# Two graph-convolution passes over gathered edges, then a softmax attention step

A Trainium2 kernel in raw Bass, and a series of changes to it. Each change is traced through the code, then its result is given.

The kernel first normalises and projects node rows tile by tile into `tab1`, and builds node degrees and `dinv`. Two passes over the edges follow: Pool gathers source rows into the ring `G`, PE multiplies them by one-hot windows in `sel` into the two PSUM tiles `agg`, and DVE adds each window into `acc` at its base. Two iterations behind, finished node tiles are consumed: PE spreads `dinv` through `diag` and `pD`, DVE scales, ACT and PE apply the dense layers, and SP stores rows into `tab2` or into `xtab` and `ltab`. A flag computed from the edge list selects a slow edge-by-edge branch when an edge falls outside its window. Counting semaphores order the engines, and an attention phase over gathered rows ends the program.

## The inputs

The reference program's inputs, by name, type and shape:

~~~text
x: float32 [12500, 256]
src: int32 [200000]
dst: int32 [200000]
L0_gnn_W_pre: float32 [256, 256]
L0_gnn_b_pre: float32 [256]
L0_gnn_W1: float32 [256, 256]
L0_gnn_b1: float32 [256]
L0_gnn_W2: float32 [256, 256]
L0_gnn_b2: float32 [256]
L0_gnn_W_post: float32 [256, 256]
L0_gnn_b_post: float32 [256]
L1_gnn_weight: float32 [256, 256]
L1_gnn_attn_l: float32 [4, 64]
L1_gnn_attn_r: float32 [4, 64]
~~~

## The kernel

This version passes the check below. Parts that the changes do not touch are left out, as marked.

~~~python
import concourse.bass as bass
from concourse import mybir
from contextlib import ExitStack
F32 = mybir.dt.float32
BF16 = mybir.dt.bfloat16
I32 = mybir.dt.int32
ALU = mybir.AluOpType
ACT = mybir.ActivationFunctionType
AX = mybir.AxisListType
P = 128
CPG = 4
WIN = 48
HALF = 2
GPI = 2 * HALF
CPH = CPG * HALF
CPI = 2 * CPH
RING = 4
LAG = 2
FB = 7
EPS = 1e-5
SLOPE = 0.01
def ceil(a, b):
    return -(-a // b)
def build_gnn(nc, x, src, dst, W_pre, b_pre, W1, b1, W2, b2, W_post, b_post, weight, attn_l,
              attn_r, out):
    N, D = x.shape
    E = src.shape[0]
    HEADS, DH = attn_l.shape
    KH = D // P
    TILES = ceil(N, P)
    LAST = N - (TILES - 1) * P
    NP = TILES * P
    ITERS = ceil(E, CPI * P)
    CHUNKS = ITERS * CPI
    GROUPS = ITERS * GPI
    FULL = E // P
    REST = E % P
    RAW = ceil(CHUNKS, P)
    XW = D + HEADS
    BATCHES = TILES // FB
    assert TILES % (2 * FB) == 0 and ITERS == TILES and KH == 2 and HEADS * DH == D
    assert RAW * P >= CHUNKS and GROUPS <= 512 and ITERS % 2 == 0 and LAG == 2
    tab1 = nc.dram_tensor("tab1", (NP, D), F32).ap()
    tab2 = nc.dram_tensor("tab2", (NP, D), F32).ap()
    xtab = nc.dram_tensor("xtab", (NP, XW), F32).ap()
    ltab = nc.dram_tensor("ltab", (NP, HEADS), F32).ap()
    dscr = nc.dram_tensor("dscr", (TILES, P), F32).ap()
    dst_row = dst.rearrange("(a e) -> a e", a=1)
    with ExitStack() as ctx:
        def sb(name, shape, dt=F32):
            return ctx.enter_context(nc.sbuf_tensor(name, shape, dt))
        def sem(name):
            return ctx.enter_context(nc.semaphore(name))
        acc = sb("acc", [P, KH, NP])
        accf = acc[:, :, :].rearrange("p h n -> p (h n)")
        idx = sb("idx", [P, CHUNKS + CPI], I32)
        fdst = sb("fdst", [P, TILES], I32)
        rel = sb("rel", [P, CHUNKS + CPI])
        base_i = sb("base_i", [1, GROUPS], I32)
        base_bc = sb("base_bc", [P, GROUPS])
        iota = sb("iota", [P, P])
        ident = sb("ident", [P, P])
        ones = sb("ones", [P, P])
        ones_b = sb("ones_b", [P, P], BF16)
        dinv = sb("dinv", [P, TILES + 1])
        G = sb("G", [P, RING * CPH, D])
        sel = sb("sel", [P, RING * CPH, WIN])
        selb = sel[:, 0:CPI // 2, :].bitcast(BF16).rearrange("p (j) w -> p (j w)")\
            .rearrange("p (j w) -> p j w", w=WIN)
        stage = sb("stage", [P, RING * CPH], I32)
        Wc = sb("Wc", [P, KH, D])
        W2s = sb("W2s", [P, KH, D])
        Wp = sb("Wp", [P, KH, D])
        Wx = sb("Wx", [P, KH, D + 2 * HEADS])
        bc_bc = sb("bc_bc", [P, D])
        bp_bc = sb("bp_bc", [P, D])
        b1c = sb("b1c", [P, KH])
        b2c = sb("b2c", [P, KH])
        xin = sb("xin", [P, 2, FB, D])
        h = sb("h", [P, 2, D])
        hT = sb("hT", [P, 2, KH, P])
        tsb = sb("tsb", [P, 2, D])
# ... lines 83 to 89 left out
        rs = sb("rs", [P, 2, 4, FB])
        drs = accf[:, 0:3 * TILES].rearrange("p (a t) -> p a t", a=3)
        degr = accf[0:TILES, 4 * TILES:4 * TILES + P]
        nrm = sb("nrm", [P, 2, 2, FB])
# ... lines 94 to 103 left out
        RW = RAW * P
# ... lines 105 to 123 left out
        agg = [ctx.enter_context(nc.psum_tensor(f"agg{i}", [P, 512], F32)) for i in range(2)]
        pD = ctx.enter_context(nc.psum_tensor("pD", [P, 512], F32))
        pA = [ctx.enter_context(nc.psum_tensor(f"pA{i}", [P, 512], F32)) for i in range(2)]
        pT = [ctx.enter_context(nc.psum_tensor(f"pT{i}", [P, 512], F32)) for i in range(2)]
        pX = ctx.enter_context(nc.psum_tensor("pX", [P, 512], F32))
# ... lines 129 to 173 left out
        g_add = sem("g_add")
        c_diag = sem("c_diag")
        c_dbc = sem("c_dbc")
        c_tmp = sem("c_tmp")
# ... lines 178 to 181 left out
        c1_acc = sem("c1_acc")
        c1_w = sem("c1_w")
        c2_x = sem("c2_x")
        c2_x1 = sem("c2_x1")
# ... lines 186 to 192 left out
        c2_xo = sem("c2_xo")
        c2_w = sem("c2_w")
        c2_dve = sem("c2_dve")
        w_idx = sem("w_idx")
# ... lines 197 to 208 left out
        f_dve = sem("f_dve")
        s_passed = {e: sem(f"s_passed_{e}") for e in ("pool", "dve")}
        block = ctx.enter_context(nc.Block())
        def hold(eng, name, signal, value):
            eng.wait_ge(signal, value)
            eng.sem_inc(s_passed[name], 1)
        def cols(t):
            return bass.ds(t * P, P)
        def staged(c, s):
            return c * (ITERS // 2 + (s < 2)) + 1
        def iterations(eng, body):
            for r in range(2):
                body(r, r, False)
            with eng.Fori(1, ITERS // 2) as u:
                for r in range(2):
                    body(u * 2 + r, r, True, u)
        @block.sync
        def _(sp):
# ... lines 227 to 247 left out
            def load_batch(n, b, tiles):
                sp.dma_start(xin[:, b, 0:tiles, :],
                             x[bass.ds(n * (FB * P), tiles * P), :].rearrange("(t p) d -> p t d", p=P))\
                  .then_inc(p_x[b], 16)
            def store_batch(n, b):
                sp.dma_start(tab1[bass.ds(n * (FB * P), FB * P), :].rearrange("(t p) d -> p t d", p=P),
                             tab[:, b, :, :]).then_inc(p_w[b], 16)
# ... lines 255 to 260 left out
            def sequence(i, loads):
                for b in range(2):
                    sp.wait_ge(p_h, i * (2 * FB) + FB * (b + 1))
                    if loads[b]:
                        load_batch(i * 2 + 2 + b, b, loads[b])
                    sp.wait_ge(p_tab, i * (2 * FB) + FB * (b + 1))
                    store_batch(i * 2 + b, b)
            SEQS = BATCHES // 2
# ... lines 269 to 273 left out
            with sp.Fori(0, TILES) as t:
                sp.wait_ge(c1_tab, t + 1)
                sp.dma_start(tab2[cols(t), :], tab[:, 0, 0, :]).then_inc(c1_w, 16)
            sp.dma_start(xin[:, 0, 0, :], x[0:P, :]).then_inc(c2_x, 16)
            def store_x(t):
                sp.wait_ge(c2_xo, t + 1)
                sp.dma_start(xtab[cols(t), :], xo[:, 0:XW]).then_inc(c2_w, 16)
                sp.dma_start(ltab[cols(t), :], xo[:, XW:XW + HEADS]).then_inc(c2_w, 16)
            with sp.Fori(0, TILES - 2) as t:
                sp.wait_ge(c2_x1, t + 1)
# ... lines 284 to 290 left out
            def store_out(b, q, tiles):
                sp.dma_start(out[bass.ds(b * FB * P, tiles * P), :].rearrange("(t p) d -> p t d", p=P),
                             ob[:, q, 0:tiles, :]).then_inc(f_out[q], 16)
# ... lines 294 to 305 left out
        def _(pool):
            pool.memset(ones[:, :], 1.0)
            pool.memset(ones_b[:, :], 1.0)
            pool.memset(ident[:, :], 0.0).then_inc(s_const, 1)
            pool.iota(iota[:, :], [[1, P]], base=0, channel_multiplier=0,
                      allow_small_or_imprecise_dtypes=True).then_inc(s_const, 1)
            pool.wait_ge(s_const, 2)
            pool.affine_select(out=ident[:, :], in_=ident[:, :], compare_op=ALU.not_equal, fill=1.0,
                               base=0, pattern=[[-1, P]], channel_multiplier=1).then_inc(s_const, 1)
            pool.iota(gchk[:, 1, :].rearrange("p (i g) -> p i g", g=GPI), [[P, ITERS], [0, GPI]],
                      base=(1 - LAG) * P, channel_multiplier=0,
                      allow_small_or_imprecise_dtypes=True).then_inc(s_gate, 1)
            def gather(to, table, index):
                return pool.indirect_dma_start(out=to, out_offset=None, in_=table,
                                               in_offset=bass.IndirectOffsetOnAxis(ap=index, axis=0))
            pool.wait_ge(s_flag, 1)
            bad = pool.value_load(flag_i[0:1, 0:1], min_val=0, max_val=1)
            for q in range(2):
                pool.wait_ge(p_w[q], 16 * (BATCHES // 2))
            with pool.If(bad == 0):
                for c, table in enumerate((tab1, tab2)):
                    if c:
                        pool.wait_ge(c1_w, 16 * TILES)
                    with pool.Fori(0, ITERS // 2) as u:
                        for s in range(RING):
                            hold(pool, "pool", g_idx[s], u + staged(c, s))
                            for j in range(CPH * s, CPH * (s + 1)):
                                gather(G[:, j, :], table, stage[:, j:j + 1]).then_inc(g_in[s], 16)
            with pool.Else():
                for c, table in enumerate((tab1, tab2)):
                    if c:
                        pool.wait_ge(c1_w, 16 * TILES)
                    with pool.Fori(0, FULL + (REST > 0)) as k:
                        hold(pool, "pool", w_idx, k + (c * (FULL + (REST > 0)) + 1))
                        gather(G[:, 0, :], table, stage[:, 0:1]).then_inc(w_in, 16)
            pool.wait_ge(c2_w, 32 * TILES)
            with pool.Fori(0, BATCHES // 2) as j:
                for q in range(2):
                    hold(pool, "pool", f_idx[q], j + 1)
                    for t in range(FB):
                        gather(xg[:, q, t, :], xtab, fst[:, q, 0, t:t + 1]).then_inc(f_in[q], 16)
                        gather(lg[:, q, t, :], ltab, fst[:, q, 1, t:t + 1]).then_inc(f_in[q], 16)
        @block.scalar
        def _(act):
            def relu_ln(o, i, b, m):
                return act.activation(o, i, ACT.Relu, bias=nrm[:, b, 1, m:m + 1], scale=nrm[:, b, 0, m:m + 1])
            def root(b, n, var, sd, at):
                act.wait_ge(var, at)
                act.activation(rs[:, b, 1, 0:n], rs[:, b, 0, 0:n], ACT.Sqrt).then_inc(sd, 1)
            root(0, FB, p_var, p_sd, 1)
            act.wait_ge(s_degc, 1)
            act.activation(drs[:, 1, :], drs[:, 0, :], ACT.Sqrt).then_inc(s_droot, 1)
            def sequence(i, first, last):
                done = i * (2 * FB)
                for m in range(2 * FB + 2):
                    if m == 5:
                        root(1, FB, p_var, p_sd, i * 2 + 2)
                    if m < 2 * FB:
                        if m % FB == 0:
                            act.wait_ge(p_ln, i * 2 + m // FB + 1)
                        relu_ln(h[:, m % 2, :], xin[:, m // FB, m % FB, :], m // FB, m % FB).then_inc(p_h, 1)
                    if 1 <= m <= 2 * FB:
                        act.wait_ge(p_hT, done + m)
                        act.copy(hT[:, (m - 1) % 2, :, :].rearrange("p k n -> p (k n)"),
                                 pT[(m - 1) % 2][:, 0:D]).then_inc(p_hTc, 1)
                    if m >= 2:
                        n = m - 2
                        if n % FB == 0 and not first:
                            act.wait_ge(p_w[n // FB], 16 * i)
                        act.wait_ge(p_t, done + n + 1)
                        act.activation(tab[:, n // FB, n % FB, :], tsb[:, n % 2, :], ACT.Copy,
                                       scale=dinv[:, bass.ds(i * (2 * FB) + n, 1)]).then_inc(p_tab, 1)
                    if m == 2 * FB - 1 and not last:
                        root(0, FB, p_var, p_sd, i * 2 + 3)
            sequence(0, True, False)
            with act.Fori(1, BATCHES // 2 - 1) as i:
                sequence(i, False, False)
            sequence(BATCHES // 2 - 1, False, True)
            for b in range(2):
                act.wait_ge(p_w[b], 16 * (BATCHES // 2))
            act.wait_ge(s_bload, 48)
            act.wait_ge(s_flag, 1)
            def tile_relu(c, t):
                T = t + c * TILES
                b = b2c if c else b1c
                act.wait_ge(c_tmp, T + 1)
                act.activation(z[:, 0, :], tmp[:, 0, :], ACT.Relu, bias=b[:, 0:1])
                act.activation(z[:, 1, :], tmp[:, 1, :], ACT.Relu, bias=b[:, 1:2]).then_inc(c_z, 1)
            def tile_rest(c, t):
                T = t + c * TILES
                if c == 0:
                    act.wait_ge(c1_w, t * 16)
                    act.wait_ge(c_a, T + 1)
                    act.activation(tab[:, 0, 0, :], pA[0][:, 0:D], ACT.Copy,
                                   scale=dinv[:, bass.ds(t, 1)]).then_inc(c1_tab, 1)
                    act.wait_ge(c1_tT, t + 1)
                    act.copy(acc[:, :, cols(t)], pT[0][:, 0:D].rearrange("p (k n) -> p k n", k=KH))\
                       .then_inc(c1_acc, 1)
                else:
                    root(0, 1, c2_var, c2_sd, t + 1)
                    act.wait_ge(c2_ln, t + 1)
                    relu_ln(h[:, 0, :].rearrange("p (k n) -> p k n", k=KH), acc[:, :, cols(t)], 0, 0)\
                        .then_inc(c2_h, 1)
                    act.wait_ge(c2_hT, t + 1)
                    act.copy(hT[:, 0, :, :].rearrange("p k n -> p (k n)"), pT[0][:, 0:D]).then_inc(c2_hTc, 1)
                    act.wait_ge(c2_w, t * 32)
                    act.wait_ge(c2_px, t + 1)
                    act.copy(xo[:, :], pX[:, 0:D + 2 * HEADS]).then_inc(c2_xo, 1)
            bad = act.value_load(flag_i[0:1, 0:1], min_val=0, max_val=1)
            with act.If(bad == 0):
                for c in range(2):
                    def put(i, r):
                        for q in range(2):
                            n = 2 * r + q
                            act.copy(stage[:, CPH * n:CPH * (n + 1)],
                                     idx[:, bass.ds(i * CPI + q * CPH, CPH)]).then_inc(g_idx[n], 1)
                    def iteration(i, r, consuming, u=0):
                        if consuming:
                            tile_relu(c, i - LAG)
                        if consuming or c or r:
                            act.wait_ge(g_agg, i * GPI + c * GROUPS)
                        put(i + 1, 1 - r)
                        if consuming:
                            tile_rest(c, i - LAG)
                    if c:
                        act.wait_ge(g_agg, GROUPS)
# ... lines 432 to 436 left out
            with act.Else():
                for c in range(2):
                    C = FULL + (REST > 0)
# ... lines 440 to 446 left out
            def put_f(b, q):
                act.copy(fst[:, q, 0, :], fdst[:, bass.ds(b * FB, FB)])
                act.copy(fst[:, q, 1, :], idx[:, bass.ds(b * FB, FB)]).then_inc(f_idx[q], 1)
            put_f(0, 0)
            put_f(1, 1)
            def exps(j, q):
                act.wait_ge(f_sh, 2 * j + q + 1)
                act.activation(sm[:, 3, :, :], sm[:, 2, :, :], ACT.Exp).then_inc(f_e, 1)
# ... lines 455 to 462 left out
        def _(pe):
            def transposes(to, of, last):
                for k in range(KH):
                    ins = pe.transpose(to[:, k * P:(k + 1) * P], of(k), ident[:, :])
                ins.then_inc(last, 1)
            def dense(to, lhsT, w, last):
                n = w.shape[-1]
                for k in range(KH):
                    ins = pe.matmul(to[:, 0:n], lhsT(k), w[:, k, :], start=(k == 0), stop=(k == KH - 1))
                ins.then_inc(last, 1)
# ... lines 473 to 507 left out
            with pe.If(bad == 0):
                with pe.Fori(0, ITERS) as i:
                    for g in range(GPI):
# ... lines 511 to 513 left out
                        for j in range(CPG):
                            ins = pe.matmul(agg[g % 2][:, 0:WIN], ones_b[:, :], selb[:, g * CPG + j, :],
                                            start=(j == 0), stop=(j == CPG - 1))
                        ins.then_inc(d_agg, 1)
            pe.wait_ge(s_din, 16)
            pe.transpose(pX[:, 0:TILES], degr, ident[0:TILES, 0:TILES]).then_inc(s_degT, 1)
            def sequence(i):
                done = i * (2 * FB)
                for m in range(2 * FB + 2):
                    if m < 2 * FB:
                        pe.wait_ge(p_h, done + m + 1)
                        transposes(pT[m % 2], lambda k: h[:, m % 2, k * P:(k + 1) * P], p_hT)
                    if 1 <= m <= 2 * FB:
                        q = (m - 1) % 2
                        pe.wait_ge(p_hTc, done + m)
                        dense(pA[q], lambda k: hT[:, q, k, :], Wc[:, :, :], p_a)
                    if m >= 2:
                        n = m - 2
                        pe.wait_ge(p_tab, done + n + 1)
                        transposes(agg[n % 2], lambda k: tab[:, n // FB, n % FB, k * P:(k + 1) * P], p_tT)
            pe.wait_ge(s_wcc, 1)
            with pe.Fori(0, BATCHES // 2) as i:
                sequence(i)
            pe.wait_ge(p_acc, TILES)
            def spread(c, t):
                pe.wait_ge(c_diag, t + (c * (TILES + 1) + 1))
                pe.matmul(pD[:, 0:P], ones[:, :], diag[:, :], start=True, stop=True).then_inc(c_dbc, 1)
            def project(c, t):
                pe.wait_ge(c_z, t + (c * TILES + 1))
                dense(pA[0], lambda k: z[:, k, :], (Wp if c else W2s)[:, :, :], c_a)
            def turn(c, t):
                if c == 0:
                    pe.wait_ge(c1_tab, t + 1)
                    transposes(pT[0], lambda k: tab[:, 0, 0, k * P:(k + 1) * P], c1_tT)
                else:
                    pe.wait_ge(c2_h, t + 1)
                    transposes(pT[0], lambda k: h[:, 0, k * P:(k + 1) * P], c2_hT)
            def attention(c, t):
                if c:
                    pe.wait_ge(c2_hTc, t + 1)
                    dense(pX, lambda k: hT[:, 0, k, :], Wx[:, :, :], c2_px)
            def consume(c, t):
                for step in (spread, project, turn, attention):
                    step(c, t)
            def group(c, i, r, g, u):
# ... lines 559 to 564 left out
                for k in range(KH):
                    for j in range(first, first + CPG):
                        ins = pe.matmul(agg[g % 2][:, k * WIN:(k + 1) * WIN],
                                        G[:, j, k * P:(k + 1) * P], sel[:, j, :],
                                        start=(j == first), stop=(j == first + CPG - 1))
# ... lines 570 to 573 left out
                    def iteration(i, r, consuming, u=0):
                        for g in range(GPI + 1):
                            if consuming and g in order:
                                order[g](c, i - LAG)
                            if g < GPI:
                                group(c, i, r, g, u)
# ... lines 580 to 582 left out
            with pe.Else():
                for c in range(2):
                    C = FULL + (REST > 0)
# ... lines 586 to 591 left out
        def _(dve):
            class Chain:
                def __init__(self, sem, at=0):
                    self.sem, self.at = sem, at
                def __call__(self, ins, more=0, apart=False):
                    self.at += 1
                    ins.then_inc(self.sem, 1)
                    if apart:
                        hold(dve, "dve", self.sem, self.at + more)
                    else:
                        dve.wait_ge(self.sem, self.at + more)
            link = Chain(s_dve)
            dve.memset(raw_s, 0)
            dve.memset(raw_d, 0).then_inc(s_pad, 1)
# ... lines 606 to 619 left out
            dve.wait_ge(s_based, 1)
            link(dve.tensor_scalar(base_bc[:, :], pX[:, 0:GROUPS], float(NP - WIN), None, ALU.min))
            link(dve.tensor_copy(base_i[0:1, :], base_bc[0:1, :]))
            relv = rel[:, 0:CHUNKS].rearrange("p (g j) -> p g j", j=CPG)
            link(dve.tensor_tensor(relv, dstT[:, 0:CHUNKS].rearrange("p (g j) -> p g j", j=CPG),
                                   base_bc[:, :].unsqueeze(2).to_broadcast([P, GROUPS, CPG]), ALU.subtract))
            link(dve.tensor_scalar(chk[:, 0, :], rel[:, 0:CHUNKS], 0.0, None, ALU.is_lt))
            link(dve.tensor_scalar(chk[:, 1, :], rel[:, 0:CHUNKS], float(WIN - 1), None, ALU.is_gt))
            link(dve.tensor_tensor(chk[:, 0, :], chk[:, 0, :], chk[:, 1, :], ALU.add))
            if CHUNKS > FULL + (REST > 0):
                link(dve.memset(chk[:, 0, FULL + (REST > 0):], 0.0))
            if REST:
                assert REST % 32 == 0
                link(dve.memset(chk[REST:P, 0, FULL:FULL + 1], 0.0))
            link(dve.tensor_reduce(fsum[:, 0:1], chk[:, 0, :], axis=AX.X, op=ALU.add))
            dve.wait_ge(s_gate, 1)
            link(dve.tensor_tensor(gchk[:, 0, :], base_bc[:, :], gchk[:, 1, :], ALU.is_lt))
            link(dve.tensor_reduce(fsum[:, 1:2], gchk[:, 0, 0:ceil(E, CPG * P)], axis=AX.X, op=ALU.add))
            dve.tensor_tensor(fsum[:, 4:5], fsum[:, 0:1], fsum[:, 1:2], ALU.add).then_inc(s_viol, 1)
            dve.wait_ge(s_vsum, 1)
            dve.tensor_scalar(flag_i[0:1, 0:1], pX[0:1, 0:1], 0.0, None, ALU.is_gt).then_inc(s_flag, 1)
            link(dve.memset(rel[:, FULL + (REST > 0):], -1.0))
            if REST:
                link(dve.memset(rel[REST:P, FULL:FULL + 1], -1.0))
            dve.wait_ge(s_wT, 1)
            for k in range(KH):
# ... lines 646 to 651 left out
            for k in range(KH):
                for a in range(2):
                    ins = dve.tensor_tensor(prod[:, k, a, :], Wx[:, k, 0:D], attn[:, a, :], ALU.mult)
            link(ins)
            for k in range(KH):
                for a in range(2):
# ... lines 658 to 662 left out
            dve.wait_ge(s_wcc, 1)
            link(dve.memset(deg, 1.0))
            dve.wait_ge(s_flag, 1)
            bad = dve.value_load(flag_i[0:1, 0:1], min_val=0, max_val=1)
            def polish(to, r, v, t, step):
                step(dve.tensor_tensor(t, r, r, ALU.mult))
                step(dve.tensor_tensor(t, t, v, ALU.mult))
                step(dve.tensor_scalar(t, t, -0.5, 1.5, ALU.mult, ALU.add))
                step(dve.tensor_tensor(to, r, t, ALU.mult))
            def variance(b, n, var):
                dve.tensor_scalar(rs[:, b, 0, 0:n], mv[:, b, 0:n, 1], EPS, None, ALU.add).then_inc(var, 1)
            def rstd(b, n, sd, at, link, last):
                dve.wait_ge(sd, at)
                link(dve.reciprocal(rs[:, b, 2, 0:n], rs[:, b, 1, 0:n]))
                polish(nrm[:, b, 0, 0:n], rs[:, b, 2, 0:n], rs[:, b, 0, 0:n], rs[:, b, 3, 0:n], link)
                dve.scalar_tensor_tensor(out=nrm[:, b, 1, 0:n], in0=mv[:, b, 0:n, 0], scalar=-1.0,
                                         in1=nrm[:, b, 0, 0:n], op0=ALU.mult, op1=ALU.mult).then_inc(last, 1)
            def moments(b, tiles, of, chain, more):
                for m in tiles:
                    for k in range(KH):
                        ins = dve.bn_stats(stats[:, m, k, :], of(m, k))
                chain(ins, more, apart=True)
                for m in tiles:
                    ins = dve.bn_aggr(mv[:, b, m, :], stats[:, m, :, :])
                return ins
            def of_batch(b):
                return lambda m, k: xin[:, b, m, k * P:(k + 1) * P]
            PAIRS = [range(m, min(m + 2, FB)) for m in range(0, FB, 2)]
# ... lines 691 to 698 left out
            def select(to, i, s, q, last):
                dve.tensor_tensor(to[:, s * CPH:(s + 1) * CPH, :],
                                  rel[:, bass.ds(i * CPI + q * CPH, CPH)].unsqueeze(2).to_broadcast([P, CPH, WIN]),
                                  iota[:, 0:WIN].unsqueeze(1).to_broadcast([P, CPH, WIN]),
                                  ALU.is_equal).then_inc(last, 1)
            def windows(g, n):
                _, values = nc.values_load_multi_w_load_instructions(
                    base_i[0:1, bass.ds(g, n)], engines=[mybir.EngineType.DVE], min_val=0,
                    max_val=NP - WIN, skip_runtime_bounds_check_because="bases are node numbers, held at NP - WIN")
                return values
            with dve.If(bad == 0):
                select(selb, 0, 0, 0, d_sel[0])
                select(selb, 0, 1, 1, d_sel[1])
                dve.sem_inc(d_add, 2)
                with dve.Fori(0, ITERS) as i:
                    at = windows(i * GPI, GPI)
                    for g in range(GPI):
                        b = at[g]
                        dve.wait_ge(d_agg, i * GPI + (g + 1))
                        dve.wait_ge(d_add, i * GPI + (g + 2))
                        dve.tensor_tensor(acc[:, 1, bass.ds(b, WIN)], acc[:, 1, bass.ds(b, WIN)],
                                          agg[g % 2][:, 0:WIN], ALU.add).then_inc(d_add, 1)
                        if g % HALF == HALF - 1:
                            select(selb, i + 1, g // HALF, g // HALF, d_sel[g // HALF])
                dve.wait_ge(d_add, GROUPS + 2)
            with dve.Else():
                with dve.Fori(0, E) as e:
                    n = dve.value_load(dst_row[0:1, bass.ds(e, 1)], min_val=0, max_val=N - 1)
                    dve.tensor_scalar(acc[:, 1, bass.ds(n, 1)], acc[:, 1, bass.ds(n, 1)], 1.0, None, ALU.add)\
                       .then_inc(w_deg, 1)
                    dve.wait_ge(w_deg, e + 1)
            dve.sem_inc(s_deg, 1)
            dve.wait_ge(s_degT, 1)
            dve.tensor_copy(drs[:, 0, :], pX[:, 0:TILES]).then_inc(s_degc, 1)
            dve.wait_ge(s_droot, 1)
            dve.memset(dinv[:, TILES:], 0.0)
            link(dve.reciprocal(drs[:, 1, :], drs[:, 1, :]))
            polish(dinv[:, 0:TILES], drs[:, 1, :], drs[:, 0, :], drs[:, 2, :], link)
            def sequence(i, last):
                done = i * (2 * FB)
                chain = Chain(p_dve)
                more = i * 20 + 10
                for m in range(2 * FB + 2):
                    if 1 <= m <= 2 * FB:
                        q = (m - 1) % 2
                        dve.wait_ge(p_a, done + m)
                        dve.tensor_tensor(tsb[:, q, :], pA[q][:, 0:D], bc_bc[:, :], ALU.add).then_inc(p_t, 1)
                    if m >= 2:
                        n = m - 2
                        dve.wait_ge(p_tT, done + n + 1)
                        dve.tensor_copy(acc[:, :, cols(done + n)],
                                        agg[n % 2][:, 0:D].rearrange("p (k n) -> p k n", k=KH)).then_inc(p_acc, 1)
                    for b, at in ((1, 0), (0, 9)):
                        if b == 0 and last:
                            continue
                        if m == at:
                            dve.wait_ge(p_x[b], 16 * i + (16 if b else 32) + (16 if b and last else 0))
                        if at <= m < at + len(PAIRS):
                            ins = moments(b, PAIRS[m - at], of_batch(b), chain, more)
                            if m == at + len(PAIRS) - 1:
                                chain(ins, more)
                                variance(b, FB, p_var)
                        if m == (5 if b else 2 * FB):
                            rstd(b, FB, p_sd, i * 2 + (2 if b else 3), lambda x: chain(x, more), p_ln)
                assert chain.at == (10 if last else 20)
            with dve.Fori(0, BATCHES // 2 - 1) as i:
                sequence(i, False)
            sequence(BATCHES // 2 - 1, True)
            dve.wait_ge(p_acc, TILES)
            def diagonal(t):
                dve.tensor_scalar(diag[:, :], ident[:, :], dinv[:, bass.ds(t, 1)], None, ALU.mult)\
                   .then_inc(c_diag, 1)
            def scaled(c, t):
                T = t + c * TILES
                dve.wait_ge(c_dbc, T + 1)
                dve.tensor_tensor(tmp[:, :, :], acc[:, :, cols(t)],
                                  pD[:, 0:P].unsqueeze(1).to_broadcast([P, KH, P]), ALU.mult).then_inc(c_tmp, 1)
                diagonal(t + 1)
            def residual(c, t):
                T = t + c * TILES
                if c:
                    chain = Chain(c2_dve)
                    more = t * 9
                    dve.wait_ge(c2_x, 16 * t + 16)
                    chain(dve.tensor_tensor(tsb[:, 0, :], xin[:, 0, 0, :], bp_bc[:, :], ALU.add), more)
                    dve.wait_ge(c_a, T + 1)
                    chain(dve.tensor_tensor(acc[:, :, cols(t)],
                                            pA[0][:, 0:D].rearrange("p (k n) -> p k n", k=KH),
                                            tsb[:, 0, :].rearrange("p (k n) -> p k n", k=KH), ALU.add), more)
                    dve.sem_inc(c2_x1, 1)
                    chain(moments(0, range(1), lambda m, k: acc[:, k, cols(t)], chain, more), more)
                    variance(0, 1, c2_var)
                    rstd(0, 1, c2_sd, t + 1, lambda x: chain(x, more), c2_ln)
                    assert chain.at == 9
            with dve.If(bad == 0):
                dve.sem_inc(g_add, 2)
                for c in range(2):
                    if c:
                        dve.wait_ge(c1_acc, TILES)
                        dve.wait_ge(c_diag, TILES + 1)
                    diagonal(0)
                    for q in range(2):
                        select(sel, 0, q, q, g_sel[q])
                    def iteration(i, r, consuming, u=0):
                        if consuming:
                            dve.wait_ge(g_add, i * GPI + (c * GROUPS + 2))
                            scaled(c, i - LAG)
                        at = windows(i * GPI, GPI)
                        for g in range(GPI):
                            if g % HALF == 0:
                                s = 2 * (1 - r) + g // HALF
                                select(sel, i + 1, s, g // HALF, g_sel[s])
                            n = i * GPI + (c * GROUPS + g)
                            dve.wait_ge(g_agg, n + 1)
                            dve.wait_ge(g_add, n + 2)
                            dve.tensor_tensor(acc[:, :, bass.ds(at[g], WIN)], acc[:, :, bass.ds(at[g], WIN)],
                                              agg[g % 2][:, 0:KH * WIN].rearrange("p (k n) -> p k n", k=KH),
                                              ALU.add).then_inc(g_add, 1)
                            if consuming and g == 1:
                                residual(c, i - LAG)
                    iterations(dve, iteration)
                    dve.wait_ge(g_add, (c + 1) * GROUPS + 2)
                    with dve.Fori(TILES - LAG, TILES) as t:
                        scaled(c, t)
                        residual(c, t)
            with dve.Else():
                C = FULL + (REST > 0)
                for c in range(2):
                    if c:
                        dve.wait_ge(c1_acc, TILES)
                        dve.wait_ge(c_diag, TILES + 1)
                    def edges(k, n):
                        dve.wait_ge(w_T, k + (c * C + 1))
                        dve.tensor_copy(tmp[:, :, :], pT[0][:, 0:D].rearrange("p (k n) -> p k n", k=KH))\
                           .then_inc(w_c, 1)
                        hold(dve, "dve", w_c, k + (c * C + 1))
                        with dve.Fori(0, n) as j:
                            d = dve.value_load(dst_row[0:1, bass.ds(k * P + j, 1)], min_val=0, max_val=N - 1)
                            dve.tensor_tensor(acc[:, :, bass.ds(d, 1)], acc[:, :, bass.ds(d, 1)],
                                              tmp[:, :, bass.ds(j, 1)], ALU.add).then_inc(w_add, 1)
                            dve.wait_ge(w_add, k * P + j + (c * E + 1))
                        dve.sem_inc(w_done, 1)
                    with dve.Fori(0, FULL) as k:
                        edges(k, P)
                    if REST:
                        edges(FULL, REST)
                    diagonal(0)
                    with dve.Fori(0, TILES) as t:
                        scaled(c, t)
                        residual(c, t)
            def attend(j, first):
                chain = Chain(f_dve)
                more = j * 16
                for q in range(2):
                    b = 2 * j + q
                    dve.wait_ge(f_in[q], j * (32 * FB) + 32 * FB)
                    chain(dve.tensor_tensor(sm[:, 0, :, :], xg[:, q, :, D:XW], lg[:, q, :, :], ALU.add), more)
                    chain(dve.scalar_tensor_tensor(out=sm[:, 1, :, :], in0=sm[:, 0, :, :], scalar=SLOPE,
                                                   in1=sm[:, 0, :, :], op0=ALU.mult, op1=ALU.max), more)
                    chain(dve.tensor_reduce(sr[:, 0, :], sm[:, 1, :, :], axis=AX.X, op=ALU.max), more)
                    dve.tensor_tensor(sm[:, 2, :, :], sm[:, 1, :, :],
                                      sr[:, 0, :].unsqueeze(2).to_broadcast([P, FB, HEADS]), ALU.subtract)\
                       .then_inc(f_sh, 1)
                    dve.wait_ge(f_e, 2 * j + q + 1)
# ... lines 863 to 885 left out
_INS = ["x", "src", "dst", "L0_gnn_W_pre", "L0_gnn_b_pre", "L0_gnn_W1", "L0_gnn_b1", "L0_gnn_W2",
        "L0_gnn_b2", "L0_gnn_W_post", "L0_gnn_b_post", "L1_gnn_weight", "L1_gnn_attn_l",
        "L1_gnn_attn_r"]
def kernel(**inputs):
# ... lines 890 to 895 left out
    for name in _INS:
        a = _np.ascontiguousarray(inputs[name])
        arrays[f"in_{name}_dram"] = a
        args.append(nc.dram_tensor(f"in_{name}_dram", a.shape, _mybir.dt.from_np(a.dtype), kind="ExternalInput").ap())
    args.append(nc.dram_tensor("out_0_dram", inputs["x"].shape, F32, kind="ExternalOutput").ap())
# ... lines 901 to 904 left out
~~~

## The check

Each version is built for the chip and then run in the instruction-level simulator with its race detector on. The run must end, and the outputs must be finite and agree with the reference within bounds. A version can fail by a data race (a PSUM bank conflict among them), a semaphore race, a deadlock, NaN or inf, wrong values, a read of memory that it has not written, or a refusal by the build. The simulator fills memory that was never written with NaN and refuses most reads of bytes that still belong to an earlier tile.

## Change 1, to the kernel above

~~~diff
--- before.py
+++ after.py
@@ -394,13 +394,13 @@
             def tile_rest(c, t):
                 T = t + c * TILES
                 if c == 0:
-                    act.wait_ge(c1_w, t * 16)
                     act.wait_ge(c_a, T + 1)
                     act.activation(tab[:, 0, 0, :], pA[0][:, 0:D], ACT.Copy,
                                    scale=dinv[:, bass.ds(t, 1)]).then_inc(c1_tab, 1)
                     act.wait_ge(c1_tT, t + 1)
                     act.copy(acc[:, :, cols(t)], pT[0][:, 0:D].rearrange("p (k n) -> p k n", k=KH))\
                        .then_inc(c1_acc, 1)
+                    act.wait_ge(c1_w, 16 * t + 16)
                 else:
                     root(0, 1, c2_var, c2_sd, t + 1)
                     act.wait_ge(c2_ln, t + 1)
~~~

In the first-pass branch of `tile_rest`, the wait on `c1_w` moves from the top of tile `t` to its end, and its value becomes `16 * t + 16`. Two things are to be checked: whether the store of tile `t` into `tab2` can complete without anything that ACT does after the wait, and whether `tab[:, 0, 0, :]` is rewritten only after the previous tile's store has read it.

ACT's `act.activation(tab[:, 0, 0, :], pA[0][:, 0:D], ACT.Copy, ...)` raises `c1_tab` to `t + 1` before the moved wait. On SP, iteration t of `sp.Fori(0, TILES)` waits for `c1_tab` to reach `t + 1` and issues the store, which adds 16 to `c1_w`. Between the two, ACT waits for `c1_tT`, raised by `turn` on PE, and `turn` itself waits for `c1_tab` at `t + 1`. After stores 0 to t the count is 16 * (t + 1), the value that ACT now waits for. Neither the store nor the transpose needs a later ACT instruction, so no circle closes.

Tile `t + 1` writes `tab[:, 0, 0, :]` in a later call of `tile_rest`, behind tile t's wait. At that point `t + 1` stores were issued and all their increments have arrived, so store t has read its source. The other reader, `turn`, is covered by `act.wait_ge(c1_tT, t + 1)`. Tile 0 needed no `c1_w` wait, since the old value there was 0; earlier batch stores from `tab` are closed by `act.wait_ge(p_w[b], 16 * (BATCHES // 2))`.

Verdict: it passes the check.

Result: the version passed the check.

## Change 2, to the kernel above

~~~diff
--- before.py
+++ after.py
@@ -826,7 +826,6 @@
                 for c in range(2):
                     if c:
                         dve.wait_ge(c1_acc, TILES)
-                        dve.wait_ge(c_diag, TILES + 1)
                     def edges(k, n):
                         dve.wait_ge(w_T, k + (c * C + 1))
                         dve.tensor_copy(tmp[:, :, :], pT[0][:, 0:D].rearrange("p (k n) -> p k n", k=KH))\
~~~

In the `Else` branch of the DVE program, the second pass no longer waits for `c_diag` to reach `TILES + 1` before `edges`. Two things are to be checked: whether `diagonal(0)` of the second pass writes `diag` only after the first pass's `diagonal(TILES)` has finished, and whether `spread` of the second pass's first tile still reads the `diag` written for it.

The first pass raises `c_diag` TILES + 1 times: once by `diagonal(0)` and once in each of TILES calls of `scaled`. The last of these, `diagonal(TILES)`, and the second pass's `diagonal(0)` are both DVE instructions, and all of the second pass's `edges` stands between them. Each `edges` copies `pT[0]` into `tmp`, and `hold(dve, "dve", w_c, ...)` stops DVE until that copy has completed; each edge's add has its own wait on `w_add`. The Trainium skill's page "VectorE: DVE Perf Modes" reports that a semaphore or one intervening DVE op removes the stale data that it measured in a same-engine read after a write. The waits on `w_c` and `w_add` are for later DVE instructions than `diagonal(TILES)`, so the two writes of `diag` are ordered without the removed line.

`spread(1, 0)` waits for `c_diag` to reach TILES + 2. The first pass supplies TILES + 1, so the missing increment is the one that the second pass's `diagonal(0)` makes on completion. The next write, `diagonal(1)`, follows `dve.wait_ge(c_dbc, T + 1)` with T = TILES, which that `spread` raises after its read. The matmul reads its own tile's `diag`.

Verdict: it passes the check.

Result: the version passed the check.

## Change 3, on top of change 1

This one passes the check and is taken as given; later changes start from it.

~~~diff
--- before.py
+++ after.py
@@ -9,7 +9,7 @@
 AX = mybir.AxisListType
 P = 128
 CPG = 4
-WIN = 48
+WIN = 64
 HALF = 2
 GPI = 2 * HALF
 CPH = CPG * HALF
@@ -62,7 +62,7 @@
         ident = sb("ident", [P, P])
         ones = sb("ones", [P, P])
         ones_b = sb("ones_b", [P, P], BF16)
-        dinv = sb("dinv", [P, TILES + 1])
+        dinv = sb("dinv", [P, TILES])
         G = sb("G", [P, RING * CPH, D])
         sel = sb("sel", [P, RING * CPH, WIN])
         selb = sel[:, 0:CPI // 2, :].bitcast(BF16).rearrange("p (j) w -> p (j w)")\
@@ -536,7 +536,7 @@
                 sequence(i)
             pe.wait_ge(p_acc, TILES)
             def spread(c, t):
-                pe.wait_ge(c_diag, t + (c * (TILES + 1) + 1))
+                pe.wait_ge(c_diag, t + (c * TILES + 1))
                 pe.matmul(pD[:, 0:P], ones[:, :], diag[:, :], start=True, stop=True).then_inc(c_dbc, 1)
             def project(c, t):
                 pe.wait_ge(c_z, t + (c * TILES + 1))
@@ -731,9 +731,8 @@
             dve.wait_ge(s_degT, 1)
             dve.tensor_copy(drs[:, 0, :], pX[:, 0:TILES]).then_inc(s_degc, 1)
             dve.wait_ge(s_droot, 1)
-            dve.memset(dinv[:, TILES:], 0.0)
             link(dve.reciprocal(drs[:, 1, :], drs[:, 1, :]))
-            polish(dinv[:, 0:TILES], drs[:, 1, :], drs[:, 0, :], drs[:, 2, :], link)
+            polish(dinv[:, :], drs[:, 1, :], drs[:, 0, :], drs[:, 2, :], link)
             def sequence(i, last):
                 done = i * (2 * FB)
                 chain = Chain(p_dve)
@@ -765,15 +764,13 @@
                 sequence(i, False)
             sequence(BATCHES // 2 - 1, True)
             dve.wait_ge(p_acc, TILES)
-            def diagonal(t):
+            def scaled(c, t):
+                T = t + c * TILES
                 dve.tensor_scalar(diag[:, :], ident[:, :], dinv[:, bass.ds(t, 1)], None, ALU.mult)\
                    .then_inc(c_diag, 1)
-            def scaled(c, t):
-                T = t + c * TILES
                 dve.wait_ge(c_dbc, T + 1)
                 dve.tensor_tensor(tmp[:, :, :], acc[:, :, cols(t)],
                                   pD[:, 0:P].unsqueeze(1).to_broadcast([P, KH, P]), ALU.mult).then_inc(c_tmp, 1)
-                diagonal(t + 1)
             def residual(c, t):
                 T = t + c * TILES
                 if c:
@@ -795,8 +792,6 @@
                 for c in range(2):
                     if c:
                         dve.wait_ge(c1_acc, TILES)
-                        dve.wait_ge(c_diag, TILES + 1)
-                    diagonal(0)
                     for q in range(2):
                         select(sel, 0, q, q, g_sel[q])
                     def iteration(i, r, consuming, u=0):
@@ -826,7 +821,6 @@
                 for c in range(2):
                     if c:
                         dve.wait_ge(c1_acc, TILES)
-                        dve.wait_ge(c_diag, TILES + 1)
                     def edges(k, n):
                         dve.wait_ge(w_T, k + (c * C + 1))
                         dve.tensor_copy(tmp[:, :, :], pT[0][:, 0:D].rearrange("p (k n) -> p k n", k=KH))\
@@ -842,7 +836,6 @@
                         edges(k, P)
                     if REST:
                         edges(FULL, REST)
-                    diagonal(0)
                     with dve.Fori(0, TILES) as t:
                         scaled(c, t)
                         residual(c, t)
~~~

## Change 4, on top of change 3

~~~diff
--- before.py
+++ after.py
@@ -383,6 +383,8 @@
             sequence(BATCHES // 2 - 1, False, True)
             for b in range(2):
                 act.wait_ge(p_w[b], 16 * (BATCHES // 2))
+            act.sem_inc(c1_w, 16)
+            act.sem_inc(c2_w, 32)
             act.wait_ge(s_bload, 48)
             act.wait_ge(s_flag, 1)
             def tile_relu(c, t):
@@ -394,6 +396,7 @@
             def tile_rest(c, t):
                 T = t + c * TILES
                 if c == 0:
+                    act.wait_ge(c1_w, t * 16 + 16)
                     act.wait_ge(c_a, T + 1)
                     act.activation(tab[:, 0, 0, :], pA[0][:, 0:D], ACT.Copy,
                                    scale=dinv[:, bass.ds(t, 1)]).then_inc(c1_tab, 1)
@@ -408,9 +411,9 @@
                         .then_inc(c2_h, 1)
                     act.wait_ge(c2_hT, t + 1)
                     act.copy(hT[:, 0, :, :].rearrange("p k n -> p (k n)"), pT[0][:, 0:D]).then_inc(c2_hTc, 1)
-                    act.wait_ge(c2_w, t * 32)
                     act.wait_ge(c2_px, t + 1)
                     act.copy(xo[:, :], pX[:, 0:D + 2 * HEADS]).then_inc(c2_xo, 1)
+                    act.wait_ge(c2_w, 32 * t + 32)
             bad = act.value_load(flag_i[0:1, 0:1], min_val=0, max_val=1)
             with act.If(bad == 0):
                 for c in range(2):
~~~

ACT adds 16 to `c1_w` and 32 to `c2_w` beforehand, `tile_rest` gains a leading wait on `c1_w`, and its `c2_w` wait moves after the `xo` copy as `32 * t + 32`. Two things are to be checked: whether Pool's waits on `c1_w` and `c2_w` cover the last tile's stores, and whether `xo` is rewritten only after both of the previous tile's stores have read it.

`act.sem_inc(c1_w, 16)` comes before the passes, and SP adds 16 per store into `tab2`, so n stores leave 16 + 16n. Pool's `pool.wait_ge(c1_w, 16 * TILES)` is unchanged and is met at n = TILES - 1. ACT gives no cover: in `tile_rest` for t = TILES - 1 both its waits on `c1_w` equal 16 * TILES, again TILES - 1 stores. The last tile's store may still run on SP's queue while Pool begins the second pass's `gather(G[:, j, :], table, ...)` from `tab2`. The Trainium skill's page "DMA: Bandwidth & Descriptors" leaves only the completion semaphore to order two DMAs, so nothing keeps these gathers from reading `tab2` while it is being written. A chip could fetch stale rows too.

`xo` holds a second fault. With 32 added beforehand, `act.wait_ge(c2_w, 32 * t + 32)` after tile t's copy is met by the stores of tiles 0 to t - 1, so tile `t + 1` may overwrite `xo` under `store_x(t)`. Pool's `32 * TILES` is short by one tile likewise. Both lie in or behind the second pass's tile work, which its gathers feed, so the `tab2` read is met first.

Verdict: it fails with a data race.

Result: the version failed with a data race.

~~~text
RaceCondition: Single-core race (core 0)
READ(tab2) without proper synchronization with prior op WRITE(tab2) that updates c1_w to 1584, but this READ only waited on c1_w >= 1568. Both are SDMA packets (numbered per (queue, engine) ring, over the whole run, in the order their producers registered them): prior is packets on HWDGE queue of SP (qSPDynamicHW) engines 0,1,2,3,4,5,6,7,8,9,10,11,12,13,14,15 (#145 on engine 0); current is packet #1569 on SWDGE queue 0 (qPoolDynamic) engine 7: different DMA queues, and nothing but a waited semaphore orders packets across queues. Remedy: wait the earlier DMA's semaphore before issuing the later [cut]
[cut]
~~~
